# Moving one row's layernorm statistics per node block from the Vector engine to the Scalar engine, with a rebalanced edge-normalise schedule

A Trainium2 kernel in raw Bass, reviewed for correctness before it was run.

## The reference

~~~python
import numpy as np
import jax
import jax.numpy as jnp
def _softmax(x, axis=-1):
    return jax.nn.softmax(x, axis=axis)
def _gelu(x):
    return jax.nn.gelu(x, approximate=True)
def _silu(x):
    return jax.nn.silu(x)
def _sigmoid(x):
    return jax.nn.sigmoid(x)
def _layernorm(x, axis=-1, eps=1e-05):
    m = jnp.mean(x, axis=axis, keepdims=True)
    v = jnp.var(x, axis=axis, keepdims=True)
    return (x - m) / jnp.sqrt(v + eps)
def _scatter_add(tgt, idx, src, axis=0):
    return tgt.at[idx].add(src)
def _segment_sum(src, seg, n):
    return jax.ops.segment_sum(src, seg, n)
kernel_name = 'mk_gnn_preln_d1_gnn_r64_6fc7b8'
def setup_inputs(seed: int=0):
    np.random.seed(seed)
    _w = jnp.asarray
    def _rec_inputs():
        import jax
        import jax.numpy as jnp
        _gk = jax.random.key(seed)
        x = -0.0003713 + 1 * jax.random.normal(jax.random.fold_in(_gk, 1), (100000, 256), jnp.float32)
        src = jax.random.randint(jax.random.fold_in(_gk, 2), (25000,), 0, 100000, jnp.int32)
        dst = jax.random.randint(jax.random.fold_in(_gk, 3), (25000,), 0, 100000, jnp.int32)
        _o = jnp.argsort(dst, stable=True)
        src = src[_o]
        dst = dst[_o]
        return (x, src, dst)
    x, src, dst = _rec_inputs()
    def _L0_gnn_setup():
        import jax, jax.numpy as jnp
        import numpy as np
        N = 50000
        E = 12500
        F = 256
        H = 4
        D = 64
        HD = H * D
        key = jax.random.key(seed)
        ks = jax.random.split(key, 16)
        s = 0.05
        inp = {'feat': jax.random.normal(ks[0], (N, F), jnp.float32), 'src': jax.random.randint(ks[1], (E,), 0, N, dtype=jnp.int32), 'dst': jax.random.randint(ks[2], (E,), 0, N, dtype=jnp.int32), 'Wq': jax.random.normal(ks[3], (F, HD), jnp.float32) * s, 'bq': jnp.zeros((HD,), jnp.float32), 'Wk': jax.random.normal(ks[4], (F, HD), jnp.float32) * s, 'bk': jnp.zeros((HD,), jnp.float32), 'Wv': jax.random.normal(ks[5], (F, HD), jnp.float32) * s, 'bv': jnp.zeros((HD,), jnp.float32), 'Wskip': jax.random.normal(ks[6], (F, HD), jnp.float32) * s, 'bskip': jnp.zeros((HD,), jnp.float32), 'Wg': jax.random.normal(ks[7], (3 * HD, 1), jnp.float32) * s, 'bg': jnp.zeros((1,), jnp.float32), 'ln_scale': jnp.ones((HD,), jnp.float32), 'ln_bias': jnp.zeros((HD,), jnp.float32), 'prelu_alpha': jnp.asarray(0.25, jnp.float32)}
        return inp
    _L0_gnn_all = _L0_gnn_setup()
    _L0_gnn_in = {k: v for k, v in _L0_gnn_all.items() if k in ('Wq', 'bq', 'Wk', 'bk', 'Wv', 'bv', 'Wskip', 'bskip', 'Wg', 'bg', 'ln_scale', 'ln_bias', 'prelu_alpha')}
    del _L0_gnn_all
    return {'x': x, 'src': src, 'dst': dst, 'L0_gnn_Wq': _L0_gnn_in['Wq'], 'L0_gnn_bq': _L0_gnn_in['bq'], 'L0_gnn_Wk': _L0_gnn_in['Wk'], 'L0_gnn_bk': _L0_gnn_in['bk'], 'L0_gnn_Wv': _L0_gnn_in['Wv'], 'L0_gnn_bv': _L0_gnn_in['bv'], 'L0_gnn_Wskip': _L0_gnn_in['Wskip'], 'L0_gnn_bskip': _L0_gnn_in['bskip'], 'L0_gnn_Wg': _L0_gnn_in['Wg'], 'L0_gnn_bg': _L0_gnn_in['bg'], 'L0_gnn_ln_scale': _L0_gnn_in['ln_scale'], 'L0_gnn_ln_bias': _L0_gnn_in['ln_bias'], 'L0_gnn_prelu_alpha': _L0_gnn_in['prelu_alpha']}
def reference(x, src, dst, L0_gnn_Wq, L0_gnn_bq, L0_gnn_Wk, L0_gnn_bk, L0_gnn_Wv, L0_gnn_bv, L0_gnn_Wskip, L0_gnn_bskip, L0_gnn_Wg, L0_gnn_bg, L0_gnn_ln_scale, L0_gnn_ln_bias, L0_gnn_prelu_alpha):
    import jax
    import jax.numpy as jnp
    def _L0_gnn_ref(feat, src, dst, Wq, bq, Wk, bk, Wv, bv, Wskip, bskip, Wg, bg, ln_scale, ln_bias, prelu_alpha):
        import jax, jax.numpy as jnp
        import numpy as np
        N = 50000
        E = 12500
        F = 256
        H = 4
        D = 64
        HD = H * D
        n = feat.shape[0]
        q = (feat @ Wq + bq).reshape(n, H, D)
        k = (feat @ Wk + bk).reshape(n, H, D)
        v = (feat @ Wv + bv).reshape(n, H, D)
        score = jnp.einsum('ehd,ehd->eh', q[src], k[dst]) / np.sqrt(D).astype(np.float32)
        m = jax.ops.segment_max(score, dst, num_segments=n)
        a = jnp.exp(score - m[dst])
        denom = jax.ops.segment_sum(a, dst, num_segments=n)
        sa = a / denom[dst]
        agg = jax.ops.segment_sum(v[src] * sa[..., None], dst, num_segments=n)
        rst = agg.reshape(n, HD)
        skip = feat @ Wskip + bskip
        gate = jax.nn.sigmoid(jnp.concatenate([skip, rst, skip - rst], axis=-1) @ Wg + bg)
        rst = gate * skip + (1.0 - gate) * rst
        mu = rst.mean(axis=-1, keepdims=True)
        var = rst.var(axis=-1, keepdims=True)
        rst = (rst - mu) * jax.lax.rsqrt(var + 1e-05) * ln_scale + ln_bias
        return jnp.where(rst > 0, rst, prelu_alpha * rst)
    h = jnp.maximum(_layernorm(x, axis=-1), 0.0)
    x = x + _L0_gnn_ref(h, src, dst, L0_gnn_Wq, L0_gnn_bq, L0_gnn_Wk, L0_gnn_bk, L0_gnn_Wv, L0_gnn_bv, L0_gnn_Wskip, L0_gnn_bskip, L0_gnn_Wg, L0_gnn_bg, L0_gnn_ln_scale, L0_gnn_ln_bias, L0_gnn_prelu_alpha)
    return x
_drawn_inputs = setup_inputs
def setup_inputs(seed=0):
    import zlib
    import numpy as np
    out = dict(_drawn_inputs(seed))
    spreads = {'L0_gnn_bq': (0.0, 0.8),
     'L0_gnn_bk': (0.0, 0.8),
     'L0_gnn_bv': (0.0, 0.273),
     'L0_gnn_bskip': (0.0, 0.1),
     'L0_gnn_ln_scale': (1.0, 0.2),
     'L0_gnn_ln_bias': (0.0, 0.1)}
    factors = {'L0_gnn_Wq': 8.0, 'L0_gnn_Wk': 8.0}
    for name, (base, spread) in spreads.items():
        noise = np.random.default_rng([zlib.crc32(name.encode()), seed]).standard_normal(out[name].shape)
        drawn = base * np.exp(spread * noise) if base else spread * noise
        out[name] = jnp.asarray(drawn.astype(out[name].dtype))
    for name, factor in factors.items():
        out[name] = (out[name] * factor).astype(out[name].dtype)
    return out
~~~

## The kernel before

This version passed the check below.

Parts that the change does not touch are left out, as marked.

~~~python
import concourse.bass as bass
from concourse import mybir
from contextlib import ExitStack
def gnn_layer(nc, x, src, dst, w_q, b_q, w_k, b_k, w_v, b_v, w_skip, b_skip, w_gate, b_gate,
              ln_scale, ln_bias, prelu_alpha, out):
    fp32 = mybir.dt.float32
    bf16 = mybir.dt.bfloat16
    i32 = mybir.dt.int32
    ALU = mybir.AluOpType
    ACT = mybir.ActivationFunctionType
    AX = mybir.AxisListType
    P = 128
    N, F = x.shape
    C = F // P
    EPS = 1e-5
    R = 4
    ROWS = P * R
    BLOCKS = -(-N // ROWS)
    XS = 8
    US = 4
    AHEAD = 5
    FIRST_SLOT = BLOCKS % XS
    MAIN = (BLOCKS - 1 - AHEAD) // XS
    E = src.shape[0]
    H = 4
    D = F // H
    V = D + 2
    T = -(-E // P)
    G = -(-T // R)
    TP = G * R
    HALF = TP // 2
    SCORE_SCALE = float(D) ** -0.5
    BIG = 1e30
    SKIP_ROW = float(1 << 20)
    META = 2 * R + R * H
    EU = 8
    EMAIN = (G - 2) // EU
    WB = dict(q=0, k=F, v=2 * F, s=2 * F + H * (D + 1), d=2 * F + H * (D + 1) + F + 1)
    BW = WB['d'] + F + 1
# ... lines 40 to 47 left out
    with ctx:
        def sb(name, shape, dt=fp32):
            return ctx.enter_context(nc.sbuf_tensor(name, shape, dt))
        def ps(name, shape, dt=fp32):
            return ctx.enter_context(nc.psum_tensor(name, shape, dt))
        def sem(name):
            return ctx.enter_context(nc.semaphore(name))
# ... lines 55 to 125 left out
        eexp = sb("eexp", [P, 2, R])
        egt = sb("egt", [P, R])
        omg = sb("omg", [P, R])
        coef = sb("coef", [P, R * H])
        mix = wy[:, 0, :, 0:F]
        mixn = wy[:, 1, :, 0:F]
        mbias = sb("mbias", [P, R])
        mstats = sb("mstats", [P, R, 6])
        mmv = sb("mmv", [P, R, 2])
        mrstd = sb("mrstd", [P, R])
        xstats = sb("xstats", [P, 2, R, 6])
        xmv = sb("xmv", [P, 2, R, 2])
        xrstd = sb("xrstd", [P, 2, R])
        pool_mark = sb("pool_mark", [P, 2, EU])
        wait_mark = sb("wait_mark", [P, 1])
        sq_scr = sb("sq_scr", [P, R, F])
        ssq = sb("ssq", [P, 2, R])
        egate = sb("egate", [P, 2, R])
        root_eps = sb("root_eps", [P, 1])
        xbias = sb("xbias", [P, 2, R])
        gate2 = sb("gate2", [P, 2, R])
        yscale = sb("yscale", [P, 2, R])
        hT_ps = ps("hT_ps", [P, 2, 512])
        y_ps = ps("y_ps", [P, R, 512])
        agg_ps = ps("agg_ps", [P, 512])
        carry_ps = ps("carry_ps", [P, 512])
        ehT_ps = hT_ps[:, 0, :]
        qk_ps = y_ps[:, 0, :]
# ... lines 154 to 157 left out
        eqT_ps = hT_ps[0:R * H, 1, P:2 * P]
        tmax_ps = hT_ps[:, 1, 2 * P:3 * P]
        cmax_ps = hT_ps[:, 1, 3 * P:3 * P + H]
        loaded = sem("weights_loaded")
        ident_ready = sem("ident_ready")
        setup_step = sem("setup_step")
        setup_done = sem("setup_done")
        x_loaded = [sem(f"x_loaded{s}") for s in range(XS)]
        u_stored = [sem(f"u_stored{s}") for s in range(US)]
        xstats_ready = sem("xstats_ready")
        xmv_ready = sem("xmv_ready")
        xvar_ready = sem("xvar_ready")
        xrstd_ready = sem("xrstd_ready")
        xbias_ready = sem("xbias_ready")
        e_xbias_ready = sem("e_xbias_ready")
        xn_ready = sem("xn_ready")
        hTps_ready = sem("hTps_ready")
        hT_ready = sem("hT_ready")
        y_ready = sem("y_ready")
        ysq_ready = sem("ysq_ready")
        egate_ready = sem("egate_ready")
        yscaled = sem("yscaled")
        gstep = sem("gstep")
        yscale_ready = sem("yscale_ready")
        u_ready = sem("u_ready")
# ... lines 183 to 185 left out
        NLOAD = 9 + 4 * C
# ... lines 187 to 240 left out
        LOOP_TURN = [None]
        def steady(engine, step, first, last):
# ... lines 243 to 248 left out
            for k in range(MAIN * XS, last):
                step(k, k % XS)
        def live(k, shift):
            return not isinstance(k, int) or 0 <= k + shift < BLOCKS
        def turns(k, j, n, shift):
            if isinstance(k, int):
                return (k + shift) // n
            return LOOP_TURN[0] * (XS // n) + (j + shift) // n
        @block.sync
        def _(sp):
            for k in range(2):
                sp.dma_start(xt[:, k, :], block_rows(x, k)).then_inc(x_loaded[k], 16)
            sp.dma_start(gate_rows[:, :, :], w_gate.rearrange("(o a f) c -> o (a f c)", o=1, a=3).to_broadcast([P, 3 * F])).then_inc(loaded, 16)
            for c in range(C):
# ... lines 263 to 265 left out
            for row, vec, n in ((bskip_bc, b_skip, F), (bq_bc, b_q, F), (bk_bc, b_k, F), (bv_bc, b_v, F), (lns_bc, ln_scale, F), (lnb_bc, ln_bias, F),
                                (alpha_bc, prelu_alpha, 1), (bgate_bc, b_gate, 1)):
                sp.dma_start(row[:, 0:n], vec.rearrange("(o f) -> o f", o=1).to_broadcast([P, n])).then_inc(loaded, 16)
            def step(k, j):
                if live(k, AHEAD):
                    if not isinstance(k, int) or k + AHEAD >= XS:
                        sp.wait_ge(pos_ready, k + AHEAD - XS + 1)
                    s = (j + AHEAD) % XS
                    sp.dma_start(xt[:, s, :], block_rows(x, k + AHEAD)).then_inc(x_loaded[s], 16)
                if live(k, -3):
                    sp.wait_ge(row_ready, k - 2)
# ... lines 277 to 288 left out
            for k in range(2, AHEAD):
                sp.dma_start(xt[:, k, :], block_rows(x, k)).then_inc(x_loaded[k], 16)
            steady(sp, step, 0, BLOCKS + 3)
            for s in range(US):
# ... lines 293 to 303 left out
        def e_live(g, shift):
            return not isinstance(g, int) or 0 <= g + shift < G
        def e_past(g, shift):
            return not isinstance(g, int) or g + shift >= 0
        def e_turns(g, j, n, shift):
            if isinstance(g, int):
                return (g + shift) // n
            return LOOP_TURN[0] * (EU // n) + (j + shift) // n
        @block.gpsimd
        def _(pool):
            nc.gpsimd.memset(ones3[:, :], 1.0).then_inc(ident_ready, 1)
            nc.gpsimd.memset(nhalf[:, :], -0.5).then_inc(ident_ready, 1)
            nc.gpsimd.memset(root_eps[:, :], EPS ** 0.5).then_inc(ident_ready, 1)
            nc.gpsimd.memset(one4[:, :], 1.0).then_inc(ident_ready, 1)
            nc.gpsimd.memset(eps4[:, :], EPS).then_inc(ident_ready, 1)
            nc.gpsimd.memset(ident[:, :], 0.0).then_inc(ident_ready, 1)
            nc.gpsimd.memset(last_row[:, :], 0.0).then_inc(ident_ready, 1)
            nc.gpsimd.memset(nat_i[:, 0, :], 0).then_inc(ident_ready, 1)
            nc.gpsimd.memset(nat_i[:, 1, :], N).then_inc(ident_ready, 1)
            nc.gpsimd.memset(nat_i[:, 2, :], N + 1).then_inc(ident_ready, 1)
            pool.wait_ge(ident_ready, 10)
            nc.gpsimd.affine_select(out=ident[:, :], in_=ident[:, :], compare_op=ALU.not_equal, fill=1.0, base=0,
                                    pattern=[[-1, P]], channel_multiplier=1).then_inc(ident_ready, 1)
            nc.gpsimd.affine_select(out=last_row[:, :], in_=last_row[:, :], compare_op=ALU.not_equal, fill=1.0, base=-(P - 1),
                                    pattern=[[0, P]], channel_multiplier=1).then_inc(ident_ready, 1)
            pool.wait_ge(ident_ready, 12)
            nc.gpsimd.memset(key_cols[:, 0:1], -1.0).then_inc(table_step, 1)
            last_node = pool.to_reg(N - 1)
            def x_rstd(k, b):
                if not isinstance(k, int) or k >= 2:
                    pool.wait_ge(xn_ready, k - 1)
                pool.wait_ge(xmv_ready, k + 1)
                nc.gpsimd.tensor_tensor(xrstd[:, b, :], xmv[:, b, :, 1], eps4[:, 0:R], ALU.add).then_inc(xvar_ready, 1)
                pool.wait_ge(xvar_ready, k + 1)
                nc.gpsimd.tensor_tensor(xrstd[:, b, :], xrstd[:, b, :], nhalf[:, 0:R], ALU.pow).then_inc(xrstd_ready, 1)
            def y_scale(k, b):
                pool.wait_ge(egate_ready, 2 * k + 2)
                nc.gpsimd.tensor_tensor(yscale[:, b, :], gate2[:, b, :], ssq[:, b, :], ALU.add).then_inc(gstep, 1)
                pool.wait_ge(gstep, k + 1)
                nc.gpsimd.tensor_tensor(yscale[:, b, :], yscale[:, b, :], nhalf[:, 0:R], ALU.pow).then_inc(yscale_ready, 1)
            def step(k, j):
                if live(k, -1):
                    y_scale(k - 1, (j - 1) % 2)
                if live(k, 3):
                    x_rstd(k + 3, (j + 1) % 2)
                if isinstance(k, int) and k == BLOCKS - 4:
# ... lines 350 to 356 left out
            def gather_first(g, j):
                if e_past(g, -EU):
                    pool.wait_ge(scattered[j % US], 16 * R * (e_turns(g, j, US, -EU) + 1))
                pool.wait_ge(table_ready, 1)
                if isinstance(g, int):
                    nc.gpsimd.tensor_copy(idx_b[:, j % EU, :], rows_idx[:, g, :]).then_inc(e_idx_ready, 1)
                else:
                    nc.gpsimd.tensor_copy(idx_b[:, j % EU, :], rows_idx[:, bass.ds(g, 1), :].rearrange("p a b -> p (a b)")).then_inc(e_idx_ready, 1)
                pool.wait_ge(e_idx_ready, g + 1)
                if e_past(g, -2):
                    pool.wait_ge(e_xn_ready, R * (g - 1))
                if e_past(g, -XS):
                    pool.wait_ge(e_prelu_ready, g - XS + 1)
                else:
                    pool.wait_ge(pos_ready, BLOCKS - XS + g + 1)
                nc.gpsimd.tensor_tensor(pool_mark[:, 0, j % EU:j % EU + 1], one4[:, 0:1], one4[:, 0:1], ALU.add)
                gather_tiles(g, j, 0, R // 2)
            def gather_tiles(g, j, first, last):
                for r in range(first, last):
# ... lines 376 to 379 left out
                    nc.gpsimd.indirect_dma_start(
                        out=xt[:, (j + FIRST_SLOT) % XS, r * F:(r + 1) * F], out_offset=None, in_=x[:, :],
                        in_offset=bass.IndirectOffsetOnAxis(ap=idx_b[:, j % EU, R + r:R + r + 1], axis=0),
                        bounds_check=last_node, oob_is_err=True).then_inc(dst_loaded[j % XS], 16)
            def edge_rstd(g, b):
                pool.wait_ge(e_mv_ready, g + 1)
                nc.gpsimd.tensor_tensor(erstd[:, b, :], emv[:, b, :, 1], eps4[:, :], ALU.add).then_inc(e_rstep, 1)
                pool.wait_ge(e_rstep, g + 1)
                nc.gpsimd.tensor_tensor(erstd[:, b, :], erstd[:, b, :], nhalf[:, :], ALU.pow).then_inc(e_rstd_ready, 1)
            x_rstd(0, 0)
            x_rstd(1, 1)
            x_rstd(2, 0)
            steady(pool, step, 0, BLOCKS + 2)
            def e_step(g, j):
# ... lines 394 to 399 left out
                if e_live(g, -3):
                    pool.wait_ge(e_mmv_ready, g - 2)
                    nc.gpsimd.tensor_tensor(mrstd[:, :], mmv[:, :, 1], eps4[:, 0:R], ALU.add).then_inc(e_mrstep, 1)
                    pool.wait_ge(e_mrstep, g - 2)
                    nc.gpsimd.tensor_tensor(mrstd[:, :], mrstd[:, :], nhalf[:, 0:R], ALU.pow).then_inc(e_mrstd_ready, 1)
                if e_live(g, -4):
                    s = (j - 4) % US
                    if isinstance(g, int) and g == 4:
                        pool.wait_ge(dense_written, 1)
                    pool.wait_ge(e_row_ready, g - 3)
                    nc.gpsimd.tensor_tensor(pool_mark[:, 1, j % EU:j % EU + 1], one4[:, 0:1], one4[:, 0:1], ALU.add)
                    for r in range(R):
# ... lines 412 to 417 left out
            for s in range(US):
                pool.wait_ge(scattered[s], 16 * R * (G // US + (s < G % US)))
        @block.vector
        def _(dve):
            setup_count = [0]
            def chain(ins):
                setup_count[0] += 1
                ins.then_inc(setup_step, 1)
                dve.wait_ge(setup_step, setup_count[0])
            def x_stats(k, j):
                b = j % 2
                dve.wait_ge(x_loaded[j % XS], 16 * (turns(k, j, XS, 0) + 1))
                for r in range(R):
                    last = nc.vector.bn_stats(xstats[:, b, r, :], xt[:, j % XS, r * F:(r + 1) * F])
                last.then_inc(xstats_ready, 1)
                dve.wait_ge(xstats_ready, k + 1)
                nc.vector.memset(wait_mark[:, :], 0.0)
                for r in range(R):
                    last = nc.vector.bn_aggr(xmv[:, b, r, :], xstats[:, b, r, :])
                last.then_inc(xmv_ready, 1)
            def x_bias(k, j):
                b = j % 2
                dve.wait_ge(xrstd_ready, k + 1)
                if not isinstance(k, int) or k >= 2:
                    dve.wait_ge(xn_ready, k - 1)
                nc.vector.scalar_tensor_tensor(out=xbias[:, b, :], in0=xmv[:, b, :, 0], scalar=-1.0, in1=xrstd[:, b, :],
                                               op0=ALU.mult, op1=ALU.mult).then_inc(xbias_ready, 1)
            def edge_stats(g, j):
                b = j % 2
                dve.wait_ge(src_loaded[j % 2], 16 * R * (e_turns(g, j, 2, 0) + 1))
                dve.wait_ge(dst_loaded[j % XS], 16 * R * (e_turns(g, j, XS, 0) + 1))
                for r in range(R):
                    nc.vector.bn_stats(estats[:, b, r, :], xsrc[:, j % 2, r * F:(r + 1) * F])
# ... lines 451 to 458 left out
            def edge_bias(g, j):
                b = j % 2
                dve.wait_ge(e_rstd_ready, g + 1)
                nc.vector.scalar_tensor_tensor(out=ebias[:, b, :], in0=emv[:, b, :, 0], scalar=-1.0, in1=erstd[:, b, :],
                                               op0=ALU.mult, op1=ALU.mult).then_inc(e_xbias_ready, 1)
            def step(k, j):
                if live(k, 3):
                    x_stats(k + 3, j + 3)
                if live(k, 0):
                    for half in range(2):
                        dve.wait_ge(ysq_ready, 4 * k + 2 * half + 2)
                        sl = slice(2 * half, 2 * half + 2)
                        nc.vector.tensor_tensor(wy[:, j % 2, sl, :], y_ps[:, sl, 0:F + 1],
                                                lns_bc[:, None, :].to_broadcast([P, 2, F + 1]), ALU.mult).then_inc(yscaled, 1)
                if live(k, 3):
                    x_bias(k + 3, j + 3)
                if live(k, -3):
# ... lines 476 to 478 left out
                    nc.vector.scalar_tensor_tensor(out=ut[:, s, :], in0=neg[:, (j - 3) % 2, :], scalar=negalpha_bc[:, 0:1],
                                                   in1=pos[:, (j - 3) % 2, :], op0=ALU.mult, op1=ALU.add).then_inc(row_ready, 1)
                if live(k, -1):
                    s = (j - 1) % US
                    dve.wait_ge(yscale_ready, k)
                    dve.wait_ge(yscaled, 2 * k)
                    if not isinstance(k, int) or k - 1 >= US:
                        dve.wait_ge(u_stored[s], 16 * turns(k, j, US, -1))
                    for r in range(R):
                        last = nc.vector.scalar_tensor_tensor(out=ut[:, s, r * F:(r + 1) * F], in0=wy[:, (j - 1) % 2, r, 0:F],
# ... lines 489 to 492 left out
                    nc.vector.scalar_tensor_tensor(out=pos[:, (j - 1) % 2, :], in0=ut[:, s, :], scalar=0.0,
                                                   in1=xt[:, (j - 1) % XS, :], op0=ALU.max, op1=ALU.add).then_inc(pos_ready, 1)
                if isinstance(k, int) and k == BLOCKS:
                    edge_stats(0, 0)
                if isinstance(k, int) and k == BLOCKS + 1:
                    edge_bias(0, 0)
            def split_bias(lo, hi):
# ... lines 500 to 502 left out
                chain(nc.vector.tensor_tensor(left, row, part[:, 0, :], ALU.subtract))
                chain(nc.vector.tensor_copy(part[:, 1, :], left))
                chain(nc.vector.tensor_tensor(left, left, part[:, 1, :], ALU.subtract))
                chain(nc.vector.tensor_copy(part[:, 2, :], left))
                chain(nc.vector.tensor_scalar(sel, part[:, 0, :], ident[0:3, 0:1], None, ALU.mult))
                chain(nc.vector.scalar_tensor_tensor(out=sel, in0=part[:, 1, :], scalar=ident[0:3, 1:2],
                                                     in1=sel, op0=ALU.mult, op1=ALU.add))
                nc.vector.scalar_tensor_tensor(out=bias3[:, lo:hi], in0=part[:, 2, :], scalar=ident[0:3, 2:3],
                                               in1=sel, op0=ALU.mult, op1=ALU.add).then_inc(setup_done, 1)
            x_stats(0, 0)
            x_stats(1, 1)
            dve.wait_ge(loaded, 16 * NLOAD)
            dve.wait_ge(ident_ready, 12)
            chain(nc.vector.memset(lns_bc[:, F:F + 1], 1.0))
            chain(nc.vector.tensor_tensor(g13_bc[:, :], gate_rows[:, 0, :], gate_rows[:, 2, :], ALU.add))
            chain(nc.vector.tensor_tensor(g23_bc[:, :], gate_rows[:, 1, :], gate_rows[:, 2, :], ALU.subtract))
            for c in range(C):
                chain(nc.vector.reduce_sum(wmean[:, c:c + 1], wskip_sb[:, c, 0:F], AX.X))
                chain(nc.vector.tensor_scalar(wmean[:, c:c + 1], wmean[:, c:c + 1], 1.0 / F, None, ALU.mult))
                chain(nc.vector.tensor_scalar(wd_sb[:, c, 0:F], wskip_sb[:, c, 0:F], wmean[:, c:c + 1], None, ALU.subtract))
                chain(nc.vector.tensor_tensor_reduce(out=setup_scr[:, :], in0=wskip_sb[:, c, 0:F], in1=g13_bc[:, :], scale=1.0,
                                                     scalar=0.0, op0=ALU.mult, op1=ALU.add, accum_out=wd_sb[:, c, F:F + 1]))
            chain(nc.vector.reduce_sum(wmean[:, C:C + 1], bskip_bc[:, :], AX.X))
            chain(nc.vector.tensor_scalar(wmean[:, C:C + 1], wmean[:, C:C + 1], 1.0 / F, None, ALU.mult))
            bd = WB['d']
# ... lines 528 to 542 left out
            SRC, DST, DSTROW, OUTROW, EQNEXT = range(5)
# ... lines 544 to 584 left out
            chain(nc.vector.tensor_tensor(meta[:, :, R:2 * R], key_g, last_key, ALU.not_equal))
            nc.vector.tensor_scalar(meta[:, :, R:2 * R], meta[:, :, R:2 * R], -BIG, None, ALU.mult).then_inc(table_ready, 1)
            dve.wait_ge(table_ready, 1)
            steady(dve, step, 0, BLOCKS + 3)
# ... lines 589 to 591 left out
            def edge_score(g, j):
# ... lines 593 to 595 left out
                q, k = qk_ring[:, j % 2, :, 0:F], qk_ring[:, j % 2, :, F:2 * F]
                nc.vector.tensor_tensor(q, q, k, ALU.mult).then_inc(e_prod_ready, 1)
                dve.wait_ge(e_prod_ready, g + 1)
                nc.vector.tensor_reduce(score[:, j % 2, :].rearrange("p (r h) -> p r h", h=H), q.rearrange("p r (h d) -> p r h d", h=H),
                                        AX.X, ALU.add).then_inc(e_score_ready, 1)
            def edge_scan(g, j):
                dve.wait_ge(e_scoreT_ready, g + 1)
                nc.vector.tensor_scalar(seg_mask[:, 1:P + 1], eqT_ps, 1.0, BIG, ALU.subtract, ALU.mult).then_inc(e_scan, 1)
                dve.wait_ge(e_scan, 2 * g + 1)
                nc.vector.tensor_tensor_scan(run_max[:, :], seg_mask[:, 0:P], scoreT_ps, -BIG, ALU.add, ALU.max).then_inc(e_scan, 1)
                dve.wait_ge(e_scan, 2 * g + 2)
                nc.vector.tensor_tensor_scan(seg_maxT[0:R * H, ::-1], seg_mask[:, P:0:-1], run_max[:, ::-1], -BIG,
                                             ALU.add, ALU.max).then_inc(e_tmax_ready, 1)
            def edge_tile_max(g, j):
                dve.wait_ge(e_tmax_ps_ready, g + 1)
# ... lines 611 to 687 left out
            def edge_mix_bias(g, j):
                dve.wait_ge(e_mrstd_ready, g + 1)
                nc.vector.scalar_tensor_tensor(out=mbias[:, :], in0=mmv[:, :, 0], scalar=-1.0, in1=mrstd[:, :],
                                               op0=ALU.mult, op1=ALU.mult).then_inc(e_mbias_ready, 1)
            def edge_ln_scale(g, j):
                dve.wait_ge(e_mixn_ready, g + 1)
                nc.vector.tensor_tensor(mixn, mixn, lns_bc[:, None, 0:F].to_broadcast([P, R, F]), ALU.mult).then_inc(e_u0, 1)
            def edge_ln_bias(g, j):
                s = j % US
# ... lines 697 to 701 left out
                nc.vector.tensor_tensor(ut[:, s, :].rearrange("p (r f) -> p r f", r=R), mixn,
                                        lnb_bc[:, None, :].to_broadcast([P, R, F]), ALU.add).then_inc(e_u_ready, 1)
            def edge_positive(g, j):
                s = j % US
                dve.wait_ge(e_u_ready, g + 1)
                nc.vector.scalar_tensor_tensor(out=pos[:, j % 2, :], in0=ut[:, s, :], scalar=0.0,
                                               in1=xt[:, (j + FIRST_SLOT) % XS, :], op0=ALU.max, op1=ALU.add).then_inc(e_prelu_ready, 1)
            def edge_row(g, j):
                dve.wait_ge(e_relu_ready, g + 1)
                dve.wait_ge(e_prelu_ready, g + 1)
                nc.vector.scalar_tensor_tensor(out=ut[:, j % US, :], in0=neg[:, j % 2, :], scalar=negalpha_bc[:, 0:1],
                                               in1=pos[:, j % 2, :], op0=ALU.mult, op1=ALU.add).then_inc(e_row_ready, 1)
            def e_step(g, j):
                if e_live(g, -1):
# ... lines 716 to 754 left out
                if e_live(g, -4):
                    edge_row(g - 4, j - 4)
                if e_live(g, -2):
                    edge_aggregate(g - 2, j - 2, 3)
                if e_live(g, -1):
                    edge_max(g - 1, j - 1, 3)
                    edge_exponents(g - 1, j - 1)
                if e_live(g, -3):
                    edge_mix_bias(g - 3, j - 3)
            e_steady(dve, e_step, 0, G + 4)
        @block.scalar
        def _(act):
            act.wait_ge(ident_ready, 12)
            def x_norm(k, j):
                b = j % 2
                act.wait_ge(xbias_ready, k + 1)
                if not isinstance(k, int) or k >= 2:
                    act.wait_ge(hTps_ready, 2 * (k - 1))
                for r in range(R):
                    last = nc.scalar.activation(xn[:, b, r * F:(r + 1) * F], xt[:, j % XS, r * F:(r + 1) * F], ACT.Identity,
                                                bias=xbias[:, b, r:r + 1], scale=xrstd[:, b, r:r + 1])
                last.then_inc(xn_ready, 1)
            def relu_transposed(k, b):
                if not isinstance(k, int) or k >= 2:
                    act.wait_ge(y_ready, 2 * (k - 1))
                for half in range(2):
                    act.wait_ge(hTps_ready, 2 * k + half + 1)
                    nc.scalar.activation(hT[:, b, half * 512:(half + 1) * 512], hT_ps[:, half, :], ACT.Relu).then_inc(hT_ready, 1)
            def step(k, j):
                if live(k, -1):
                    b = (j - 1) % 2
                    act.wait_ge(yscaled, 2 * k)
                    nc.scalar.activation(egate[:, b, :], wy[:, b, :, F], ACT.Exp, scale=-1.0).then_inc(egate_ready, 1)
                    act.wait_ge(egate_ready, 2 * k - 1)
                    nc.scalar.activation(gate2[:, b, :], egate[:, b, :], ACT.Square, scale=EPS ** 0.5,
                                         bias=root_eps[:, 0:1]).then_inc(egate_ready, 1)
                if live(k, 1):
                    relu_transposed(k + 1, (j + 1) % 2)
                if live(k, 2):
                    x_norm(k + 2, j + 2)
                if live(k, 0):
                    for r in range(R):
                        if r == 0 and (not isinstance(k, int) or k >= 2):
                            act.wait_ge(gstep, k - 1)
                        if r % 2 == 0:
                            act.wait_ge(y_ready, 2 * k + r // 2 + 1)
                        nc.scalar.activation(sq_scr[:, r, :], y_ps[:, r, 0:F], ACT.Square, scale=F ** -0.5,
                                             accum_out=ssq[:, j % 2, r:r + 1]).then_inc(ysq_ready, 1)
                if live(k, -2):
                    act.wait_ge(u_ready, k - 1)
                    if not isinstance(k, int) or k >= 4:
                        act.wait_ge(row_ready, k - 3)
                    nc.scalar.activation(neg[:, j % 2, :], ut[:, (j - 2) % US, :], ACT.Relu, scale=-1.0).then_inc(neg_ready, 1)
            x_norm(0, 0)
            x_norm(1, 1)
            relu_transposed(0, 0)
            steady(act, step, 0, BLOCKS + 2)
            def edge_norm(g, j, r):
                b = j % 2
                act.wait_ge(e_xbias_ready, g + 1)
                if e_past(g, -1):
                    act.wait_ge(e_hTps_ready, R * (g - 1) + r + 1)
                for side, rows in enumerate((xsrc[:, j % 2, :], xt[:, (j + FIRST_SLOT) % XS, :])):
                    c = side * R + r
                    last = nc.scalar.activation(xn[:, side, r * F:(r + 1) * F], rows[:, r * F:(r + 1) * F], ACT.Identity,
                                                bias=ebias[:, b, c:c + 1], scale=erstd[:, b, c:c + 1])
                last.then_inc(e_xn_ready, 1)
# ... lines 822 to 831 left out
            def e_step(g, j):
                for r in range(R):
# ... lines 834 to 851 left out
                        nc.scalar.copy(sk_ring[:, j % 4, r, :], sk_ps).then_inc(e_vsk_copied, 1)
                    if r in (1, 2) and e_live(g, -2):
                        rescale_carried(g - 2, j - 2, r - 1)
                    if r == 0 and e_live(g, -2):
                        act.wait_ge(e_expo_ready, g - 1)
                        nc.scalar.activation(aw[:, j % 2, :, :], expo[:, :, :], ACT.Exp, scale=SCORE_SCALE).then_inc(e_aw_ready, 1)
                    if r == 0 and e_live(g, -3):
                        act.wait_ge(e_logit_ready, g - 2)
                        nc.scalar.activation(eexp[:, (j - 3) % 2, :], logit[:, :], ACT.Exp, scale=-1.0).then_inc(e_eexp_ready, 1)
                    if r == 2 and e_live(g, 1):
                        edge_norm(g + 1, j + 1, 0)
                        edge_norm(g + 1, j + 1, 1)
                        edge_norm(g + 1, j + 1, 2)
                    if r == 2 and e_live(g, -4):
                        act.wait_ge(e_u_ready, g - 3)
                        if e_past(g, -6):
                            act.wait_ge(e_row_ready, g - 5)
                        u = ut[:, (j - 4) % US, :]
                        nc.scalar.activation(neg[:, j % 2, :], u, ACT.Relu, scale=-1.0).then_inc(e_relu_ready, 1)
                    if r == 3 and e_live(g, 1):
                        edge_norm(g + 1, j + 1, 3)
                    if r == 1 and e_live(g, -4):
                        act.wait_ge(e_mbias_ready, g - 3)
                        if e_past(g, -5):
                            act.wait_ge(e_u_ready, g - 4)
                        for q in range(R):
                            last = nc.scalar.activation(mixn[:, q, :], mix[:, q, :], ACT.Identity,
                                                        bias=mbias[:, q:q + 1], scale=mrstd[:, q:q + 1])
                        last.then_inc(e_mixn_ready, 1)
                    if r == 3 and e_live(g, -2):
                        rescale_carried(g - 2, j - 2, 3)
            for r in range(R):
                edge_norm(0, 0, r)
            edge_relu(0, 0)
            e_steady(act, e_step, 0, G + 4)
        @block.tensor
        def _(pe):
            pe.wait_ge(ident_ready, 12)
            def transposes(k, b):
                pe.wait_ge(xn_ready, k + 1)
                for half in range(2):
                    if not isinstance(k, int) or k >= 1:
                        pe.wait_ge(hT_ready, 2 * (k - 1) + half + 1)
                    for q in range(4):
                        c = 4 * half + q
                        last = nc.tensor.transpose(hT_ps[:, half, q * P:(q + 1) * P], xn[:, b, c * P:(c + 1) * P], ident[:, :])
                    last.then_inc(hTps_ready, 1)
            def project(k, b):
                for r in range(R):
                    if r % 2 == 0:
                        pe.wait_ge(hT_ready, 2 * k + r // 2 + 1)
                        if not isinstance(k, int) or k >= 1:
                            pe.wait_ge(yscaled, 2 * (k - 1) + r // 2 + 1)
                    nc.tensor.matmul(y_ps[:, r, 0:F + 1], ones3[:, :], bias3[:, WB["d"]:WB["d"] + F + 1], start=True, stop=False)
                    for c in range(C):
# ... lines 907 to 915 left out
            transposes(0, 0)
            pe.wait_ge(table_step, 2)
            for h in range(2):
                for n in range(5):
                    last = nc.tensor.transpose((agg_ps, carry_ps)[h][:, n * HALF:(n + 1) * HALF], nat_f[:, n, h * P:(h + 1) * P],
                                               ident[0:HALF, 0:HALF])
            last.then_inc(table_ps_ready, 1)
            pe.wait_ge(setup_done, 1)
            step(0, 0)
            pe.wait_ge(table_step, 3)
            nc.tensor.matmul(agg_ps[:, 0:TP], last_row[:, :], key_cols[:, 0:TP], start=True, stop=True).then_inc(table_ps_ready, 1)
            steady(pe, step, 1, BLOCKS)
            pe.wait_ge(setup_done, 2)
            pe.wait_ge(yscaled, 2 * BLOCKS)
            def edge_transposes(g, r):
                t = g * R + r
                pe.wait_ge(e_xn_ready, t + 1)
                if e_past(g, -1) or r >= 1:
                    pe.wait_ge(e_hT_ready, t)
                for side in range(2):
                    for c in range(C):
# ... lines 937 to 945 left out
            def score_rows(g, j):
                pe.wait_ge(e_score_ready, g + 1)
                pe.wait_ge(e_meta_ready, g + 1)
                if e_past(g, -1):
                    pe.wait_ge(e_max_ready, R * g)
                nc.tensor.transpose(scoreT_ps, score[:, j % 2, :], ident[:, :])
                nc.tensor.transpose(eqT_ps, meta_b[:, j % 2, 2 * R:META], ident[:, :]).then_inc(e_scoreT_ready, 1)
            def tile_maxima(g, j):
                pe.wait_ge(e_tmax_ready, 2 * g + 1)
                carried_max(g, j, 0)
                nc.tensor.transpose(tmax_ps, seg_maxT[:, :], ident[:, :]).then_inc(e_tmax_ps_ready, 1)
                if e_past(g, -1):
                    pe.wait_ge(e_same_ready, g)
                for r in range(R):
                    last = nc.tensor.transpose(keyrow_ps[:, r * P:(r + 1) * P], meta_b[:, j % 2, r:r + 1].to_broadcast([P, P]), ident[:, :])
                last.then_inc(e_keyrow_ready, 1)
            def carried_max(g, j, r):
                if e_past(g, -1) or r >= 1:
                    pe.wait_ge(e_max_ready, R * g + r)
                prev = maxes[:, (j - (r == 0)) % 2, (r - 1) % R, :]
                nc.tensor.matmul(cmax_ps, last_row[:, :], prev, start=True, stop=True).then_inc(e_cmax_ps_ready, 1)
            def aggregate(g, j, r):
                pe.wait_ge(e_vals_ready, g + 1)
                pe.wait_ge(e_same_ready, g + 1)
                if e_past(g, -1) or r >= 1:
                    pe.wait_ge(e_state_ready, R * g + r)
                nc.tensor.matmul(agg_ps[:, 0:H * V], same[:, j % 2, r * P:(r + 1) * P], vals[:, r, :], start=True, stop=True)
                prev = state[:, (j - (r == 0)) % 2, (r - 1) % R, :]
                nc.tensor.matmul(carry_ps[:, 0:H * V], last_row[:, :], prev, start=True, stop=True).then_inc(e_agg_ps_ready, 1)
            def e_step(g, j):
                for r in range(R):
                    t = g * R + r
                    if e_live(g, 0):
                        pe.wait_ge(e_hT_ready, t + 1)
                        if e_past(g, -1) or r >= 1:
                            pe.wait_ge(e_qk_copied, t)
                        project_edges(qk_ps[:, 0:F], 0, r, [wq_sb[:, c, :] for c in range(C)], WB['q'], F)
                        project_edges(qk_ps[:, F:2 * F], 1, r, [wk_sb[:, c, :] for c in range(C)], WB['k'], F).then_inc(e_qk_ps_ready, 1)
# ... lines 984 to 1009 left out
_NAMES = ['x', 'src', 'dst', 'L0_gnn_Wq', 'L0_gnn_bq', 'L0_gnn_Wk', 'L0_gnn_bk', 'L0_gnn_Wv', 'L0_gnn_bv',
          'L0_gnn_Wskip', 'L0_gnn_bskip', 'L0_gnn_Wg', 'L0_gnn_bg', 'L0_gnn_ln_scale', 'L0_gnn_ln_bias',
          'L0_gnn_prelu_alpha']
def kernel(**inputs):
# ... lines 1014 to 1018 left out
    for name in _NAMES:
# ... lines 1020 to 1023 left out
        args.append(nc.dram_tensor(f"in_{name}", a.shape, mybir.dt.from_np(a.dtype), kind="ExternalInput").ap())
    shape = inputs['x'].shape
    args.append(nc.dram_tensor("out_rows", shape, mybir.dt.float32, kind="ExternalOutput").ap())
# ... lines 1027 to 1030 left out
~~~

## The change

The change relieves the Vector engine in the dense node loop: of the four rows per partition in a block, three keep `bn_stats`/`bn_aggr`, and the fourth gets its mean and sum of squared deviations from two Scalar activations with `accum_out`. GpSimd multiplies the variance column by `var_scale` (1, 1, 1, 1/F) before adding epsilon and taking the power, so all four rows share one path afterwards. A new semaphore, `xrow_ready`, hands the fourth row over. In the edge phase the third `edge_norm` of the next group moves from slot r == 2 to r == 3 to even out the Scalar work.

~~~diff
--- before.py
+++ after.py
@@ -134,11 +134,13 @@
         mmv = sb("mmv", [P, R, 2])
         mrstd = sb("mrstd", [P, R])
         xstats = sb("xstats", [P, 2, R, 6])
         xmv = sb("xmv", [P, 2, R, 2])
+        var_scale = sb("var_scale", [P, R])
         xrstd = sb("xrstd", [P, 2, R])
         pool_mark = sb("pool_mark", [P, 2, EU])
         wait_mark = sb("wait_mark", [P, 1])
+        row_scr = sb("row_scr", [P, F])
         sq_scr = sb("sq_scr", [P, R, F])
         ssq = sb("ssq", [P, 2, R])
         egate = sb("egate", [P, 2, R])
         root_eps = sb("root_eps", [P, 1])
@@ -166,8 +168,9 @@
         u_stored = [sem(f"u_stored{s}") for s in range(US)]
         xstats_ready = sem("xstats_ready")
         xmv_ready = sem("xmv_ready")
         xvar_ready = sem("xvar_ready")
+        xrow_ready = sem("xrow_ready")
         xrstd_ready = sem("xrstd_ready")
         xbias_ready = sem("xbias_ready")
         e_xbias_ready = sem("e_xbias_ready")
         xn_ready = sem("xn_ready")
@@ -312,30 +315,35 @@
         @block.gpsimd
         def _(pool):
             nc.gpsimd.memset(ones3[:, :], 1.0).then_inc(ident_ready, 1)
             nc.gpsimd.memset(nhalf[:, :], -0.5).then_inc(ident_ready, 1)
+            nc.gpsimd.memset(var_scale[:, 0:R - 1], 1.0).then_inc(ident_ready, 1)
+            nc.gpsimd.memset(var_scale[:, R - 1:R], 1.0 / F).then_inc(ident_ready, 1)
             nc.gpsimd.memset(root_eps[:, :], EPS ** 0.5).then_inc(ident_ready, 1)
             nc.gpsimd.memset(one4[:, :], 1.0).then_inc(ident_ready, 1)
             nc.gpsimd.memset(eps4[:, :], EPS).then_inc(ident_ready, 1)
             nc.gpsimd.memset(ident[:, :], 0.0).then_inc(ident_ready, 1)
             nc.gpsimd.memset(last_row[:, :], 0.0).then_inc(ident_ready, 1)
             nc.gpsimd.memset(nat_i[:, 0, :], 0).then_inc(ident_ready, 1)
             nc.gpsimd.memset(nat_i[:, 1, :], N).then_inc(ident_ready, 1)
             nc.gpsimd.memset(nat_i[:, 2, :], N + 1).then_inc(ident_ready, 1)
-            pool.wait_ge(ident_ready, 10)
+            pool.wait_ge(ident_ready, 12)
             nc.gpsimd.affine_select(out=ident[:, :], in_=ident[:, :], compare_op=ALU.not_equal, fill=1.0, base=0,
                                     pattern=[[-1, P]], channel_multiplier=1).then_inc(ident_ready, 1)
             nc.gpsimd.affine_select(out=last_row[:, :], in_=last_row[:, :], compare_op=ALU.not_equal, fill=1.0, base=-(P - 1),
                                     pattern=[[0, P]], channel_multiplier=1).then_inc(ident_ready, 1)
-            pool.wait_ge(ident_ready, 12)
+            pool.wait_ge(ident_ready, 14)
             nc.gpsimd.memset(key_cols[:, 0:1], -1.0).then_inc(table_step, 1)
             last_node = pool.to_reg(N - 1)
             def x_rstd(k, b):
                 if not isinstance(k, int) or k >= 2:
                     pool.wait_ge(xn_ready, k - 1)
                 pool.wait_ge(xmv_ready, k + 1)
-                nc.gpsimd.tensor_tensor(xrstd[:, b, :], xmv[:, b, :, 1], eps4[:, 0:R], ALU.add).then_inc(xvar_ready, 1)
-                pool.wait_ge(xvar_ready, k + 1)
+                pool.wait_ge(xrow_ready, 2 * k + 2)
+                nc.gpsimd.tensor_tensor(xrstd[:, b, :], xmv[:, b, :, 1], var_scale[:, :], ALU.mult).then_inc(xvar_ready, 1)
+                pool.wait_ge(xvar_ready, 2 * k + 1)
+                nc.gpsimd.tensor_tensor(xrstd[:, b, :], xrstd[:, b, :], eps4[:, 0:R], ALU.add).then_inc(xvar_ready, 1)
+                pool.wait_ge(xvar_ready, 2 * k + 2)
                 nc.gpsimd.tensor_tensor(xrstd[:, b, :], xrstd[:, b, :], nhalf[:, 0:R], ALU.pow).then_inc(xrstd_ready, 1)
             def y_scale(k, b):
                 pool.wait_ge(egate_ready, 2 * k + 2)
                 nc.gpsimd.tensor_tensor(yscale[:, b, :], gate2[:, b, :], ssq[:, b, :], ALU.add).then_inc(gstep, 1)
@@ -426,14 +434,14 @@
                 dve.wait_ge(setup_step, setup_count[0])
             def x_stats(k, j):
                 b = j % 2
                 dve.wait_ge(x_loaded[j % XS], 16 * (turns(k, j, XS, 0) + 1))
-                for r in range(R):
+                for r in range(R - 1):
                     last = nc.vector.bn_stats(xstats[:, b, r, :], xt[:, j % XS, r * F:(r + 1) * F])
                 last.then_inc(xstats_ready, 1)
                 dve.wait_ge(xstats_ready, k + 1)
                 nc.vector.memset(wait_mark[:, :], 0.0)
-                for r in range(R):
+                for r in range(R - 1):
                     last = nc.vector.bn_aggr(xmv[:, b, r, :], xstats[:, b, r, :])
                 last.then_inc(xmv_ready, 1)
             def x_bias(k, j):
                 b = j % 2
@@ -511,9 +519,9 @@
                                                in1=sel, op0=ALU.mult, op1=ALU.add).then_inc(setup_done, 1)
             x_stats(0, 0)
             x_stats(1, 1)
             dve.wait_ge(loaded, 16 * NLOAD)
-            dve.wait_ge(ident_ready, 12)
+            dve.wait_ge(ident_ready, 14)
             chain(nc.vector.memset(lns_bc[:, F:F + 1], 1.0))
             chain(nc.vector.tensor_tensor(g13_bc[:, :], gate_rows[:, 0, :], gate_rows[:, 2, :], ALU.add))
             chain(nc.vector.tensor_tensor(g23_bc[:, :], gate_rows[:, 1, :], gate_rows[:, 2, :], ALU.subtract))
             for c in range(C):
@@ -763,9 +771,9 @@
                     edge_mix_bias(g - 3, j - 3)
             e_steady(dve, e_step, 0, G + 4)
         @block.scalar
         def _(act):
-            act.wait_ge(ident_ready, 12)
+            act.wait_ge(ident_ready, 14)
             def x_norm(k, j):
                 b = j % 2
                 act.wait_ge(xbias_ready, k + 1)
                 if not isinstance(k, int) or k >= 2:
@@ -773,15 +781,25 @@
                 for r in range(R):
                     last = nc.scalar.activation(xn[:, b, r * F:(r + 1) * F], xt[:, j % XS, r * F:(r + 1) * F], ACT.Identity,
                                                 bias=xbias[:, b, r:r + 1], scale=xrstd[:, b, r:r + 1])
                 last.then_inc(xn_ready, 1)
+            def row_stats(k, j):
+                b, row = j % 2, xt[:, j % XS, (R - 1) * F:R * F]
+                act.wait_ge(x_loaded[j % XS], 16 * (turns(k, j, XS, 0) + 1))
+                nc.scalar.activation(row_scr[:, :], row, ACT.Identity, scale=1.0 / F,
+                                     accum_out=xmv[:, b, R - 1, 0:1]).then_inc(xrow_ready, 1)
+                act.wait_ge(xrow_ready, 2 * k + 1)
+                nc.scalar.activation(row_scr[:, :], row, ACT.Square, scale=-1.0, bias=xmv[:, b, R - 1, 0:1],
+                                     accum_out=xmv[:, b, R - 1, 1:2]).then_inc(xrow_ready, 1)
             def relu_transposed(k, b):
                 if not isinstance(k, int) or k >= 2:
                     act.wait_ge(y_ready, 2 * (k - 1))
                 for half in range(2):
                     act.wait_ge(hTps_ready, 2 * k + half + 1)
                     nc.scalar.activation(hT[:, b, half * 512:(half + 1) * 512], hT_ps[:, half, :], ACT.Relu).then_inc(hT_ready, 1)
             def step(k, j):
+                if live(k, 3):
+                    row_stats(k + 3, j + 3)
                 if live(k, -1):
                     b = (j - 1) % 2
                     act.wait_ge(yscaled, 2 * k)
                     nc.scalar.activation(egate[:, b, :], wy[:, b, :, F], ACT.Exp, scale=-1.0).then_inc(egate_ready, 1)
@@ -804,9 +822,12 @@
                     act.wait_ge(u_ready, k - 1)
                     if not isinstance(k, int) or k >= 4:
                         act.wait_ge(row_ready, k - 3)
                     nc.scalar.activation(neg[:, j % 2, :], ut[:, (j - 2) % US, :], ACT.Relu, scale=-1.0).then_inc(neg_ready, 1)
+            row_stats(0, 0)
+            row_stats(1, 1)
             x_norm(0, 0)
+            row_stats(2, 2)
             x_norm(1, 1)
             relu_transposed(0, 0)
             steady(act, step, 0, BLOCKS + 2)
             def edge_norm(g, j, r):
@@ -860,16 +881,16 @@
                         nc.scalar.activation(eexp[:, (j - 3) % 2, :], logit[:, :], ACT.Exp, scale=-1.0).then_inc(e_eexp_ready, 1)
                     if r == 2 and e_live(g, 1):
                         edge_norm(g + 1, j + 1, 0)
                         edge_norm(g + 1, j + 1, 1)
-                        edge_norm(g + 1, j + 1, 2)
                     if r == 2 and e_live(g, -4):
                         act.wait_ge(e_u_ready, g - 3)
                         if e_past(g, -6):
                             act.wait_ge(e_row_ready, g - 5)
                         u = ut[:, (j - 4) % US, :]
                         nc.scalar.activation(neg[:, j % 2, :], u, ACT.Relu, scale=-1.0).then_inc(e_relu_ready, 1)
                     if r == 3 and e_live(g, 1):
+                        edge_norm(g + 1, j + 1, 2)
                         edge_norm(g + 1, j + 1, 3)
                     if r == 1 and e_live(g, -4):
                         act.wait_ge(e_mbias_ready, g - 3)
                         if e_past(g, -5):
@@ -885,9 +906,9 @@
             edge_relu(0, 0)
             e_steady(act, e_step, 0, G + 4)
         @block.tensor
         def _(pe):
-            pe.wait_ge(ident_ready, 12)
+            pe.wait_ge(ident_ready, 14)
             def transposes(k, b):
                 pe.wait_ge(xn_ready, k + 1)
                 for half in range(2):
                     if not isinstance(k, int) or k >= 1:
~~~

## The check

The check is the build for the chip, then a run in the instruction-level simulator with its race detector on. The run must end, and the outputs must be finite and agree with the reference within bounds. The ways it can end:

A. it passes
B. a data race: two accesses to the same memory (SBUF, PSUM or DRAM) that nothing orders, a PSUM bank conflict among them
C. a semaphore race: a wait that different increments can meet, or an increment or clear that is not ordered with a wait and can change what the wait sees
D. deadlock or hang: instructions wait on each other for ever, whether the build finds the cycle, the simulator stops, or the run times out
E. NaN or inf turns up in an output or on the way
F. wrong values: finite, but they differ from the reference by more than the check allows
G. a read of memory that was never written or still holds another tile's data, or an access out of bounds
H. the build refuses the kernel: no space, an operand or instruction that the hardware rules do not allow, or a check of the builder such as low-precision accumulation
I. the chip stops the program with an error

## The review, before the run

**`xmv[:, b, R-1, :]`.** It is written only by `row_stats`; `bn_aggr` now covers rows 0..2.
- GpSimd reads it after `pool.wait_ge(xrow_ready, 2 * k + 2)`. The Vector engine reads it in `x_bias` after `xrstd_ready`, which follows that wait.
- Reuse: `row_stats(k+3)` in step k overwrites the buffer of block k+1. `x_norm(k+1)` in step k-1 already waited for `xbias_ready` k+2, so both readers are done.
- Prologue: `row_stats(2, 2)` stands after `x_norm(0, 0)`, and `row_stats(3)` follows `x_norm(1, 1)`. Safe.
- The bias read in the second activation is covered by `act.wait_ge(xrow_ready, 2 * k + 1)`.

**Counts.**
- `xrow_ready` rises by 2 per block, all from the Scalar engine in order.
- `xvar_ready` now rises by 2, with waits 2k+1 and 2k+2.
- `ident_ready` has 12 memsets plus 2 selects. The visible waits moved to 12 and 14.
- The code that loads `nat_i` is not shown. If it waits for the old count of 10, two of the three `nat_i` memsets would now come after that count.

**`xt` slots.** `row_stats` waits on `x_loaded` with the same `turns` expression as `x_stats`. The slot is reloaded only after `pos_ready`, which follows `x_norm(k)`, issued after `row_stats(k)`. Safe.

**Deadlock.**
- In step k, `row_stats(k+3)` needs only the load issued in the sync engine's step k-2.
- GpSimd's `x_rstd(k+3)` needs the start of Scalar step k. `x_norm(k+2)` needs `x_bias` from Vector step k-1.
- In the prologue, `x_rstd(2)` needs `row_stats(2)`, which needs only `x_norm(0)` and a load. No cycle found.

**Edge phase.** The order of `edge_norm` calls is unchanged. Group-level reuse waits use `R * (g - 1)`, which still ends at r = 3. The visible waits give no reason for PE to need row 2 of the next group before slot 3.

**Numerics.** The sum of x/256 is the mean. The sum of (mean − x)² times the exact 1/256 is the population variance, as `bn_aggr` gives. `accum_out` starts fresh each time, as the existing `ssq` use relies on. Identity and Square need no risky table.

**Space.** `row_scr` adds 1 KiB per partition. That is probably fine, but the total is not visible.

**`row_scr`, the least trusted place.** It is a single `[P, F]` scratch written by both activations of every `row_stats`.
- Within one call, the wait on 2k+1 orders the two writes.
- Between calls, the second activation of block k and the first of block k+1 write the same 1 KiB. No line waits for `xrow_ready` 2k+2 on the Scalar engine.
- From step 1 on, `act.wait_ge(egate_ready, 2 * k - 1)` observes a later Scalar instruction, so the previous `row_stats` is known to be done.
- The prologue has no such cover. `row_stats(0)` to `row_stats(1)` has only a wait on `x_loaded[1]`.
- `row_stats(1)` to `row_stats(2)` has `x_norm(0)`, whose wait proves `xrow_ready` only up to 2, while the write in question is the fourth.
- `row_stats(2)` to `row_stats(3)` sees proof up to 4 where 6 is needed. `row_stats(3)` to `row_stats(4)` sees 6 where 8 is needed.

These are write-after-write pairs on one engine, and nothing reads the values, so results cannot suffer. Whether the run stops depends on whether the detector takes program order on one engine as ordering for two writes. The old code avoided the case: `sq_scr` is `[P, R, F]`, one slot for each of four back-to-back Squares, and `pool_mark` has `EU` slots. `wait_mark`, which has one slot, is rewritten only after a wait on a later Vector instruction. That habit suggests such pairs are reported, and no line closes this one.

Chances: A 0.41, B 0.48, C 0.02, D 0.03, E 0.01, F 0.02, G 0.01, H 0.02, I 0.00

Forecast: B

## The result

The version failed with a data race.

~~~text
RaceCondition: Single-core race (core 0)
WRITE(row_scr) without proper synchronization with prior op WRITE(row_scr) which is Activation instruction #2, but this WRITE is only synchronized with Activation instructions through #1.
Prior Instruction I-6115 : ACT Activation wait:S[xrow_ready]>=1 out=[dt.float32@row_scr_set:[[256, 128], [1, 256]], dt.float32@xmv_set+7:[[16, 128], [1, 1]]] in=[dt.float32@xt_set+768:[[8192, 128], [1, 256]], dt.float32@xmv_set+6:[[16, 128], [1, 1]], -1, 0] func=ActivationFunctionType.Square  update:S[xrow_ready]++1
Current Instruction I-6117 : ACT Activation wait:S[x_loaded1]>=16 out=[dt.float32@row_scr_set:[[256, 128], [1, 256]], dt.float32@xmv_set+14:[[16, 128], [1, 1]]] in=[dt.float32@xt_set+1792:[[8192, 128], [1, 256]], 0, 0.00390625, 0] func=ActivationFunctionType.Identity  update:S[xrow_ready]++1
~~~

## The repair

A later version passed the same check. Against the failing version:

~~~diff
--- before.py
+++ after.py
@@ -133,19 +133,18 @@
         mstats = sb("mstats", [P, R, 6])
         mmv = sb("mmv", [P, R, 2])
         mrstd = sb("mrstd", [P, R])
         xstats = sb("xstats", [P, 2, R, 6])
         xmv = sb("xmv", [P, 2, R, 2])
         var_scale = sb("var_scale", [P, R])
         xrstd = sb("xrstd", [P, 2, R])
         pool_mark = sb("pool_mark", [P, 2, EU])
         wait_mark = sb("wait_mark", [P, 1])
-        row_scr = sb("row_scr", [P, F])
         sq_scr = sb("sq_scr", [P, R, F])
         ssq = sb("ssq", [P, 2, R])
         egate = sb("egate", [P, 2, R])
         root_eps = sb("root_eps", [P, 1])
         xbias = sb("xbias", [P, 2, R])
         gate2 = sb("gate2", [P, 2, R])
         yscale = sb("yscale", [P, 2, R])
         hT_ps = ps("hT_ps", [P, 2, 512])
         y_ps = ps("y_ps", [P, R, 512])
@@ -779,22 +778,22 @@
                 if not isinstance(k, int) or k >= 2:
                     act.wait_ge(hTps_ready, 2 * (k - 1))
                 for r in range(R):
                     last = nc.scalar.activation(xn[:, b, r * F:(r + 1) * F], xt[:, j % XS, r * F:(r + 1) * F], ACT.Identity,
                                                 bias=xbias[:, b, r:r + 1], scale=xrstd[:, b, r:r + 1])
                 last.then_inc(xn_ready, 1)
             def row_stats(k, j):
                 b, row = j % 2, xt[:, j % XS, (R - 1) * F:R * F]
                 act.wait_ge(x_loaded[j % XS], 16 * (turns(k, j, XS, 0) + 1))
-                nc.scalar.activation(row_scr[:, :], row, ACT.Identity, scale=1.0 / F,
+                nc.scalar.activation(vals[:, 2 * b, 0:F], row, ACT.Identity, scale=1.0 / F,
                                      accum_out=xmv[:, b, R - 1, 0:1]).then_inc(xrow_ready, 1)
                 act.wait_ge(xrow_ready, 2 * k + 1)
-                nc.scalar.activation(row_scr[:, :], row, ACT.Square, scale=-1.0, bias=xmv[:, b, R - 1, 0:1],
+                nc.scalar.activation(vals[:, 2 * b + 1, 0:F], row, ACT.Square, scale=-1.0, bias=xmv[:, b, R - 1, 0:1],
                                      accum_out=xmv[:, b, R - 1, 1:2]).then_inc(xrow_ready, 1)
             def relu_transposed(k, b):
                 if not isinstance(k, int) or k >= 2:
                     act.wait_ge(y_ready, 2 * (k - 1))
                 for half in range(2):
                     act.wait_ge(hTps_ready, 2 * k + half + 1)
                     nc.scalar.activation(hT[:, b, half * 512:(half + 1) * 512], hT_ps[:, half, :], ACT.Relu).then_inc(hT_ready, 1)
             def step(k, j):
                 if live(k, 3):
~~~

## Which parts matter

Each of these was run through the same check:

- only the part of the repair at lines 788 to 791 (from `nc.scalar.activation(row_scr[:, :], row, ACT.Identity, scale=1.0 / F,`) of the failing version: passed the check

## Why

**The fault.** `row_scr = sb("row_scr", [P, F])` is one slot, and both activations of every `row_stats` call write all of it. Inside a call, `act.wait_ge(xrow_ready, 2 * k + 1)` puts the Identity before the Square. Between the first five calls (blocks 0 to 4), nothing makes the Scalar engine wait for the previous call's Square.

**The order that trips the check.** The prologue runs `row_stats(0, 0)` and then `row_stats(1, 1)`.

- The Identity of block 0 is Activation #1 and takes `xrow_ready` to 1. The Square of block 0 is Activation #2 and takes it to 2.
- I-6115 is that Square. It waits for `xrow_ready` >= 1, and its accumulator goes to `xmv_set+7`, which is b = 0, row 3, column 1 (3 * 2 + 1).
- I-6117 is the Identity of block 1. Its accumulator goes to `xmv_set+14`, which is 8 + 6: b = 1, row 3, column 0. Its input `xt_set+1792` is 1024 + 768: slot 1, row 3.
- The only wait on I-6117 is `x_loaded1` >= 16, which a DMA meets and which says nothing about the Scalar engine.

The last Scalar completion the engine has observed is therefore the 1 that I-6115 waited for. That is the tool's "only synchronized with Activation instructions through #1" against a prior write that is #2. The detector does not take program order on the Scalar engine as ordering two overlapping writes.

By count, the next three pairs are open in the same way, though the run stopped at the first:

| Next call | Proven by the earlier call's own wait | Needed |
|---|---|---|
| `row_stats(2)` | 3 | 4 |
| `row_stats(3)` | 5 | 6 |
| `row_stats(4)` | 7 | 8 |

From block 5 on, `act.wait_ge(egate_ready, 2 * k - 1)` in the preceding step observes an activation issued after the previous `row_stats`.

**The repair.** The two outputs move to `vals[:, 2 * b, 0:F]` and `vals[:, 2 * b + 1, 0:F]`, that is, four slots by block parity and pass. `aggregate` feeds `vals[:, r, :]` into H * V = 264 columns, so 256 fit.

A slot is now rewritten only two blocks later, and existing waits cover that distance:

- The Identity of block k + 2 comes after block k + 1's wait for 2k + 3, and the earlier writer of its slot raised the count to 2k + 1.
- The Square of block k + 2 itself waits for 2k + 5, and its slot's earlier writer raised the count to 2k + 2.

The unordered pair no longer exists, so this cures what the detector reported rather than hiding it. No wait was added.

The partial run decides which lines matter: the two activation lines alone passed the check. Deleting the `row_scr` declaration only returns its 1 KiB per partition. `var_scale`, the new `ident_ready` counts and the moved `edge_norm` stayed as they were and had no part in the failure.

A start-of-call wait on `xrow_ready` for 2k, with `row_scr` kept, should also order the pairs (not run).

**Not settled.** The lines that write `vals` in the edge phase are left out. That its last dense-phase use is ordered before them rests on the passing run, not on a line that can be quoted.

## On a chip

Only the checker should object: every use of `row_scr` is in the change, both are outputs, and nothing reads it, so either order of the writes leaves the results the same. This rests on the code; no chip run is shown.

## The review in hindsight

The review named the cause and chose the right letter. The deciding step was "`row_stats(0)` to `row_stats(1)` has only a wait on `x_loaded[1]`", which is the pair the tool reported. It listed what the Scalar engine had waited for and did not accept issue order as proof.

It left open whether the detector counts program order on one engine. It then used the older code as evidence: `sq_scr` has a slot for each of four back-to-back Squares.

One gap is in the counts for the later pairs. It gives "up to 2", "up to 4" and 6, which are what the `x_norm` waits alone prove. Each earlier `row_stats` already waits for `xrow_ready` 2k + 1, so the proof is 3, 5 and 7. Each is still one short of the needed 4, 6 and 8, so the conclusion holds.

Its doubt about a hidden wait on the old `ident_ready` count did no harm in this check: those counts were kept and the repaired version passed.

## What to carry to other kernels

When an instruction is added for its accumulator only, treat its throwaway main output as a real write, and ask which wait orders it after the previous write to the same bytes. In this check, program order on one engine did not order two writes, even to a scratch that nothing reads. Count prologue calls and the loop's first steps separately from the steady loop, because waits that cover the loop may not have begun yet. Enough rotating slots can let existing waits cover the reuse without a new one.
